# A change to a kernel

A Trainium2 kernel in raw Bass. Each change is traced through the code before it is run; then its result is given, and at the end why.

## The inputs

From the reference program:

~~~python
kernel_name = 'mk_gps_d1_gnn_r8_e2f42a'
~~~

The reference program's inputs, by name, type and shape:

~~~text
x: float32 [6250, 256]
src: int32 [200000]
dst: int32 [200000]
L0_gnn_W0: float32 [256, 256]
L0_gnn_b0: float32 [256]
L0_gnn_g0: float32 [256]
L0_gnn_beta0: float32 [256]
L0_gnn_W1: float32 [256, 256]
L0_gnn_b1: float32 [256]
L0_gnn_g1: float32 [256]
L0_gnn_beta1: float32 [256]
L0_mix_w_qkv: float32 [1536, 256]
L0_mix_w_out: float32 [256, 512]
L0_mix_b_out: float32 [256]
L0_ffn_Wr: float32 [256, 8]
L0_ffn_br: float32 [8]
L0_ffn_W1: float32 [8, 256, 512]
L0_ffn_b1: float32 [8, 512]
L0_ffn_W2: float32 [8, 512, 256]
L0_ffn_b2: float32 [8, 256]
L0_ffn_gamma: float32 [256]
L0_ffn_beta: float32 [256]
~~~

## The kernel

This version passes the check below. Parts that the changes do not touch are left out, as marked.

~~~python
from contextlib import ExitStack
import concourse.bass as bass
from concourse import mybir
F32 = mybir.dt.float32
F16 = mybir.dt.float16
BF16 = mybir.dt.bfloat16
I32 = mybir.dt.int32
U16 = mybir.dt.uint16
ALU = mybir.AluOpType
ACT = mybir.ActivationFunctionType
AX = mybir.AxisListType
P = 128
N = 6250
E = 200000
D = 256
DC = D // P
NT = 50
LAST = N // P
RB = LAST + 1
EC = 1564
NP = NT // 2
XW = 2 * D + 2
# ... lines 23 to 25 left out
NE, F = 8, 512
# ... lines 27 to 29 left out
CAP = float(-(-N * 5 // (4 * NE)))
LG_W = 11
W = 1 << LG_W
LG_P = 7
LG_I = LG_W + LG_P
# ... lines 35 to 44 stand in the diff
HEAVY = NT - 1
HALF = NT // 2
# ... lines 47 to 58 stand in the diff
ROUNDS = 2 * LG_P
ROW_WINDOWS, FIRST_TICK, TICKS = 10, 11, LG_W * (LG_W + 1) // 2
NORM_AT = {TICKS - (ROW_WINDOWS - 1 - w) * 16 // 3: w for w in range(ROW_WINDOWS)}
WINDOWS = [2] * ROW_WINDOWS + [0, 3, 0, 3, 1, 3, 1, 3, 2, 3, 3, 3, 3, 2]
BLOCKS = [-(-EC // (1 << k)) for k in range(LG_W + 1)]
BODY, EDGE = 1536, 32
assert BODY % 512 == 0 and EC > BODY and EC <= BODY + EDGE and EC % 4 == 0
WSTART = [sum(WINDOWS[:w]) for w in range(len(WINDOWS) + 1)]
# ... lines 67 to 89 stand in the diff
    return AHEAD_AT + m * (AHEAD_END - AHEAD_AT) // len(AHEAD)
AHEAD_LAST = [max(ahead_group(m) for m, (k, cb) in enumerate(AHEAD) if k == n) for n in range(7)]
SLAB_AT = {**{AHEAD_AT - 4 + k: k for k in range(4)}, **{AHEAD_LAST[k] + 2: 4 + k for k in range(4)}}
assert len(SLAB_AT) == 8 and max(SLAB_AT) < STEPS // 4
REST_AT = 200
# ... lines 95 to 97 left out
class Chain:
    def __init__(self, eng, sem):
        self.eng, self.sem, self.n, self.at = eng, sem, 0, 0
    def link(self, ins):
        ins.then_inc(self.sem, 1)
        self.n += 1
        self.eng.wait_ge(self.sem, self.at + self.n)
        if not isinstance(self.at, int):
            self.eng.nop(nofuse=True)
# ... lines 107 to 112 left out
        self.at, self.n = 0, first + count * links
# ... lines 114 to 129 left out
def gps_layer(nc, x, src, dst, w0, b0, g0, be0, w1, b1, g1, be1, wq, wkv, wo, bo,
              wr, br, fw1, fb1, fw2, fb2, ga, be, out):
    ctx = ExitStack()
    with ctx:
        def sb(name, shape, dt=F32):
            return ctx.enter_context(nc.sbuf_tensor(name, shape, dt))
        def sem(name):
            return ctx.enter_context(nc.semaphore(name))
# ... lines 138 to 144 left out
        outer = sb("outer", [P, NT * XW // 2])
        xn = sb("xn", [P, NT * D])
        tabs = sb("tabs", [P, NT * XW // 2])
        ringf = sb("ring", [P, NT * P])
        big = sb("big", [P, 4096])
# ... lines 150 to 168 left out
        fvec = sb("out_vectors", [P, 2 * D])
# ... lines 170 to 173 left out
        xs, res = outer[:, 0:NT * D], tabs[:, 0:NT * D]
        xtab = [b[:, :].bitcast(F16).rearrange("p (t c) -> p t c", c=XW) for b in (tabs, outer)]
        mean_acc = val[:, :].bitcast(F32)[:, 0:2 * D]
        e_src, e_dst = xn[:, 0:EC].bitcast(I32), xn[:, EC:2 * EC].bitcast(I32)
        e_t1, e_t2 = xn[:, 2 * EC:3 * EC].bitcast(I32), xn[:, 3 * EC:4 * EC].bitcast(I32)
        sort = [ringf[:, 0:W], ringf[:, W:2 * W]]
        zero_t = ringf[:, 6144:6208].bitcast(F16)
        chunk1 = ringf[:, 6208:6224]
        shift = ringf[:, 6272:6400]
        sgn = small[:, 302:304]
# ... lines 184 to 190 stand in the diff
        chunk_end = outer[:, 12032:12049]
        chunk_end_q = outer[:, 12052:12069]
# ... lines 193 to 209 stand in the diff
        eq = tabs[:, 6144:6144 + W // 2 + 1].bitcast(F16)
        quarter = tabs[:, 7200:7200 + W // 2].bitcast(F16)
        last = tabs[:, 8224:8224 + W // 2].bitcast(F16)
        vh = tabs[:, 9248:9248 + W // 2].bitcast(F16)
        r_first, r_eq = tabs[0:1, 10272:10400], tabs[0:1, 10400:10529]
# ... lines 215 to 217 left out
        h_cell, h_node, h_tmp, h_part = (heavy[:, n:n + 1].bitcast(I32) for n in (1, 2, 3, 4))
# ... lines 219 to 231 left out
        g_s = big[:, 0:512]
        gw = [big[:, 512:1024], big[:, 1024:1536]]
        gvec = [(big[:, 1536:1792], big[:, 1792:2048]), (big[:, 2048:2304], big[:, 2304:2560])]
        fw1_in, fw2_in = ringf[:, 0:2048], ringf[:, 2048:4096]
        w1p = big[:, 0:2048].bitcast(F16).rearrange("p (h c) -> p h c", h=2)
        w2p = big[:, 2048:4096].bitcast(F16).rearrange("p (h c) -> p h c", h=2)
        xfp = xtab[1]
        hid = [ringf[:, 4096 + n * 512:4096 + (n + 1) * 512] for n in range(2)]
        hp = ringf[:, 0:2048].bitcast(F16).rearrange("p (s h c) -> p s h c", s=4, h=2)
        gab, beb = fvec[:, 0:D], fvec[:, D:2 * D]
        brow = [big[:, 2560:2816], big[:, 2816:3072]]
# ... lines 243 to 249 stand in the diff
        slab_a = [outer[:, n * 1600:(n + 1) * 1600].bitcast(F16).rearrange("p (c r) -> p c r", r=P) for n in range(4)]
        rest_a = [outer[:, 6400 + n * 64:6464 + n * 64].bitcast(F16) for n in range(4)]
        iota_b = small[:, 50:100]
        mean_all, var_all = mv[:, 0:NT], mv[:, NT:2 * NT]
        mean_s, mean_row = ringf[:, 0:D], ringf[0:1, D:2 * D]
        ps = ctx.enter_context(nc.psum_tensor("banks", [P, 4096], F32))
        bank = [ps[:, n * 512:(n + 1) * 512] for n in range(8)]
# ... lines 257 to 275 left out
        def two(ap):
# ... lines 277 to 283 left out
        s_const = sem("constants")
# ... lines 285 to 289 left out
        s_dec, s_conv = sem("key_fields"), sem("key_fields_as_f16")
        s_first, s_firstp, s_diff = sem("first_steps"), sem("first_steps_shifted"), sem("field_differences")
        s_past, s_piece, s_ready = sem("chunks_past"), sem("piece_product"), sem("piece_ready")
        s_upto, s_uptop, s_ends = sem("cells_reached"), sem("cell_ends_product"), sem("cell_ends")
        s_hot, s_step, s_free = sem("one_hots"), sem("steps_done"), sem("cell_banks_free")
# ... lines 295 to 297 left out
        s_dve = sem("dve_chain")
# ... lines 299 to 355 left out
        def _(sp):
            sp.dma_start(e_src, src).then_inc(s_edges, 16)
            sp.dma_start(e_dst, dst).then_inc(s_edges, 16)
# ... lines 359 to 365 left out
            for l, (w, g, b, r) in enumerate(((w0, g0, be0, b0), (w1, g1, be1, b1))):
                sp.dma_start(gw[l].rearrange("p (c e) -> p c e", c=DC), w.rearrange("(c p) e -> p c e", p=P)).then_inc(s_w, 16)
                sp.dma_start(gvec[l][0], g.to_broadcast([P, D])).then_inc(s_w, 16)
                sp.dma_start(gvec[l][1], b.to_broadcast([P, D])).then_inc(s_w, 16)
                sp.dma_start(brow[l], r.to_broadcast([P, D])).then_inc(s_w, 16)
            sp.dma_start(borow, bo).then_inc(s_w, 16)
# ... lines 372 to 374 left out
            sp.dma_start(rests.rearrange("(b p) c -> p b c", p=P), zero_t.unsqueeze(1).to_broadcast([P, RB, P])).then_inc(s_zeroed, 16)
# ... lines 376 to 378 left out
            def xT_pair(p):
                sp.dma_start(two(xT[p % 2]), xt_out[p * 2 * P:(p + 1) * 2 * P, :].rearrange("(t p) d -> p t d", p=P)).then_inc(s_xtin[p % 2], 16)
            def x_pair(p):
                sp.dma_start(two(xin[p % 2]), x[p * 2 * P:(p + 1) * 2 * P, :].rearrange("(t p) d -> p t d", p=P)).then_inc(s_xin[p % 2], 16)
            sp.wait_ge(s_conv, 3)
# ... lines 384 to 401 left out
            def spill_pair(p):
                sp.wait_ge(s_oa, p + 1)
                sp.dma_start(spill[p * 2 * P:(p + 1) * 2 * P, :].rearrange("(t p) d -> p t d", p=P),
                             two(xin[p % 2])).then_inc(s_spill[p % 2], 16)
            def write_table(l, p):
                sp.wait_ge(s_lo[l], p + 1)
                sp.dma_start(table[l][bass.ds(p * 2 * P, 2 * P), :].rearrange("(t p) c -> p t c", p=P),
                             xtab[l][:, bass.ds(p * 2, 2), 0:2 * D]).then_inc(s_tab[l], 16)
            def slab_ahead(k):
                tile_of, h = k // 2, k % 2
                if k == 0:
                    sp.wait_ge(s_ready, len(PB) - 1)
# ... lines 414 to 426 left out
            for n in range(NG):
# ... lines 428 to 436 left out
                    sp.wait_ge(s_spill[p % 2], p // 2 * 16)
                    x_pair(p)
                if n in WRITE_AT:
                    write_table(0, WRITE_AT[n])
# ... lines 441 to 448 stand in the diff
                for q in range(tiles):
                    for h in range(2):
                        slot, k = q * 2 + h, q * 2 + h
                        if l == 1:
# ... lines 453 to 458 left out
                        rows = bass.ds((p * 2 + q) * P, P)
# ... lines 460 to 465 left out
            for n in range(2):
                sp.wait_ge(s_held[n], 16 * sum(k % 2 == n for k in range(G // CW)))
            sp.wait_ge(s_hcell, 16)
            sp.wait_ge(s_step, STEPS)
# ... lines 470 to 477 left out
            sp.dma_start(gab, ga.to_broadcast([P, D])).then_inc(s_fvec, 16)
            sp.dma_start(beb, be.to_broadcast([P, D])).then_inc(s_fvec, 16)
# ... lines 480 to 491 left out
            _, chosen = nc.values_load_multi_w_load_instructions(small[0:1, 64:66].bitcast(I32), engines=(mybir.EngineType.SP,),
                                                                 min_val=0, max_val=NE - 1)
            for k, v in enumerate(chosen):
                sp.dma_start(fw1_in[:, k * 1024:(k + 1) * 1024].rearrange("p (c f) -> p c f", c=DC),
                             fw1[bass.ds(v, 1), :, :].rearrange("o (c p) f -> p (o c) f", p=P)).then_inc(s_fw1, 16)
                sp.dma_start(small[:, 80 + 4 * k:84 + 4 * k], fb1[bass.ds(v, 1), :, :].rearrange("o p c -> p (o c)")).then_inc(s_fw1, 16)
            for k, v in enumerate(chosen):
                sp.dma_start(fw2_in[:, k * 1024:(k + 1) * 1024].rearrange("p (c f) -> p c f", c=F // P),
                             fw2[bass.ds(v, 1), :, :].rearrange("o (c p) f -> p (o c) f", p=P)).then_inc(s_fw2, 16)
                sp.dma_start(b2two[:, k * D:(k + 1) * D], fb2[bass.ds(v, 1), :].to_broadcast([P, D])).then_inc(s_fw2, 16)
# ... lines 502 to 509 left out
        def _(pool):
            ch = Chain(pool, s_pre)
            pool.memset(zero_t, 0.0).then_inc(s_zt, 1)
            for b in range(2):
                pool.iota(sort[b].bitcast(I32)[:, EC:W], [[1, W - EC]], base=0, channel_multiplier=W - EC).then_inc(s_padk, 1)
            pool.iota(h_part, [[0, 1]], base=0, channel_multiplier=1 << CB_SH).then_inc(s_const, 1)
            ch.link(pool.memset(small[:, :], 0.0))
            pool.iota(iota_b, [[1, NT]], base=0, channel_multiplier=0, allow_small_or_imprecise_dtypes=True).then_inc(s_const, 1)
            pool.iota(h_step, [[NCB, NRG - 1]], base=NCB, channel_multiplier=0, allow_small_or_imprecise_dtypes=True).then_inc(s_const, 1)
            pool.memset(ones[:, :], 1.0).then_inc(s_const, 1)
            pool.memset(ones_b[:, :], 1.0).then_inc(s_const, 1)
# ... lines 521 to 523 left out
            pool.affine_select(out=ident[:, :], in_=ident[:, :], compare_op=ALU.not_equal, fill=1.0, base=0,
                               pattern=[[-1, P]], channel_multiplier=1).then_inc(s_const, 1)
            pool.affine_select(out=valid[:, :], in_=valid[:, :], compare_op=ALU.is_ge, fill=0.0, base=N - LAST * P - 1,
                               pattern=[[0, 1]], channel_multiplier=-1).then_inc(s_const, 1)
            pool.affine_select(out=shift, in_=shift, compare_op=ALU.not_equal, fill=1.0, base=1,
                               pattern=[[-1, P]], channel_multiplier=1).then_inc(s_const, 1)
            pool.iota(sgn[:, 0:1].bitcast(I32), [[0, 1]], base=0, channel_multiplier=1).then_inc(s_const, 1)
# ... lines 531 to 539 stand in the diff
            pool.wait_ge(s_zeroed, 16)
            pool.wait_ge(s_ends, 1)
            for g in range(G):
                if g == REST_AT:
                    pool.wait_ge(s_heavy, 1)
                    pool.indirect_dma_start(rest, bass.IndirectOffsetOnAxis(ap=h_cell, axis=0), hval[:, 0:1], None).then_inc(s_hcell, 16)
                end, = loaded(nc, ends[:, g:g + 1], mybir.EngineType.Pool, STEPS)
                pool.wait_ge(s_step, end)
# ... lines 548 to 553 left out
            def heavy_rows(l):
                pool.wait_ge(s_tab[l], NP * 16)
                pool.indirect_dma_start(xtab[l][:, HEAVY, 0:2 * D], None, table[l],
                                        bass.IndirectOffsetOnAxis(ap=h_node, axis=0)).then_inc(s_hrow[l], 16)
# ... lines 558 to 570 left out
            def residual_beta(p):
                pool.tensor_tensor(two(tile(res, p * 2, 2)), two(tile(res, p * 2, 2)), both(beb), op=ALU.add).then_inc(s_resb, 1)
# ... lines 573 to 586 left out
            with pool.Fori(0, NP) as p:
                pool.tensor_tensor(two(tile(xn, p * 2, 2)), two(tile(xn, p * 2, 2)), both(b2row), op=ALU.add).then_inc(s_xfb, 1)
        @block.scalar
        def _(act):
            act.wait_ge(s_const, CONSTS)
            def norm(t):
                act.activation(tile(xn, t), tile(xs, t), ACT.Identity, bias=nmr[:, t:t + 1], scale=rstd[:, t:t + 1]).then_inc(s_nrm, 1)
            def mix_xT(t):
# ... lines 595 to 598 left out
                act.activation(xT[t % 2][:, 0:D], bank[6][:, 0:D], ACT.Copy).then_inc(s_mxT, 1)
# ... lines 600 to 644 left out
            for n in range(ROUNDS):
                to = sort[1 - home[n]]
                if n % 2 == 0:
                    d, r = 1 << n // 2, min(4 << n // 2, P)
                    for h in range(2):
                        half = slice(h * W // 2, (h + 1) * W // 2)
                        act.wait_ge(s_turned, 2 * n + 1 + h)
                        act.activation(signed(to[:, half], d, r)[0], signed(ps[:, half], d, r)[0], ACT.Copy, scale=-1.0).then_inc(s_evict, 1)
                else:
                    act.wait_ge(s_turned, 2 * n + 1)
                    act.activation(to[:, 0:W // 2], ps[:, 0:W // 2], ACT.Copy).then_inc(s_evict, 1)
                w = ROW_WINDOWS + n
                window(w)
                if n < ROUNDS - 1:
# ... lines 659 to 666 stand in the diff
            kv_stds(ROW_WINDOWS + ROUNDS - 1)
            act.activation(hkeys, sort[home[ROUNDS]], ACT.Copy).then_inc(s_conv, 1)
            for g in range(G):
                b, c = g // CW % 2, g % CW
                act.wait_ge(s_done, g + 1)
                if c == 0 and g >= 2 * CW:
                    act.wait_ge(s_held[b], g // (2 * CW) * 16)
                rg, cb = g // NCB, g % NCB - c
                q = min(GR // P, RB - rg * (GR // P))
                cell_bank = bank[(g + 1) % NBK][:, 0:q * P]
                act.activation(held[:, b, 0:q, c, :], cell_bank.rearrange("p (q r) -> p q r", r=P), ACT.Copy, scale=0.25).then_inc(s_cell, 1)
                act.activation(cell_bank, cell_bank, ACT.Copy, scale=0.0).then_inc(s_free, 1)
# ... lines 679 to 682 left out
            def table_high(l, p):
                act.activation(xtab[l][:, bass.ds(p * 2, 2), 0:D], two(tile(xn, p * 2, 2)), ACT.Copy,
                               scale=scale_c[:, l:l + 1]).then_inc(s_hi, 1)
            def zT(l, p, b):
# ... lines 687 to 692 left out
                act.activation(xTs[b][:, 0, :], bank[4 + b], ACT.Copy, scale=zsc[:, l:l + 1]).then_inc(s_zc[l], 1)
            def h_rows(l, p, b):
                act.wait_ge(s_h[l], p + 1)
                act.nop(nofuse=True)
                act.activation(tile(xn, p * 2, 2), bank[6 + b], ACT.Copy, scale=fsc[:, 12 + l:13 + l]).then_inc(s_hc[l], 1)
# ... lines 698 to 705 left out
            def xfT(p):
                act.wait_ge(s_ft, p + 1)
                act.activation(xfp[:, p * 2:p * 2 + 2, 0:D], two(bank[XF_BANKS[p % 3]]), ACT.Copy, scale=X_SCALE).then_inc(s_fc, 1)
# ... lines 709 to 755 left out
            for k in range(2):
                act.activation(w1p[:, 0, k * 1024:(k + 1) * 1024], fw1_in[:, k * 1024:(k + 1) * 1024], ACT.Copy,
                               scale=fsc[:, 0:1]).then_inc(s_w1h, 1)
            for k in range(2):
                act.wait_ge(s_w2t, k + 1)
                act.activation(w2p[:, 0, k * 1024:(k + 1) * 1024], fw2_in[:, k * 1024:(k + 1) * 1024], ACT.Copy).then_inc(s_w2h, 1)
            act.activation(small[:, 316:317], small[:, 317:318], ACT.Gelu)
            def gelus(g, nt, before):
                w = nt * P
                for j in range(FJ):
# ... lines 766 to 770 left out
                    act.activation(hid[j % 2][:, 0:w], bank[4 + j % 4][:, 0:w], ACT.Gelu,
                                   bias=small[:, 80 + j:81 + j], scale=fsc[:, 10:11]).then_inc(s_gelu, 1)
# ... lines 773 to 778 left out
                    act.activation(hp[:, j % 4, 0, 0:w], hid[j % 2][:, 0:w], ACT.Copy, scale=fsc[:, 2:3]).then_inc(s_hhi, 1)
# ... lines 780 to 791 left out
        def _(pe):
            mm = pe.matmul
            PARTS = ((0, 0), (0, 1), (1, 0))
            pe.wait_ge(s_const, CONSTS)
# ... lines 796 to 850 left out
            mm(bank[6][:, 0:1], shift, chunk_end[:, CH:CH + 1], start=True, stop=True).then_inc(s_firstp, 1)
            dots_to(NT)
            mm(bank[7], zeros[:, 0:P], zeros, start=False, stop=True).then_inc(s_dots, 1)
            def piece_part(q, j):
                n = PB[q + 1] - PB[q]
                pe.wait_ge(s_past, q * (CH + 1) + j + 1)
# ... lines 857 to 875 left out
            pe.wait_ge(s_ends, 1)
# ... lines 877 to 879 left out
            m.then_inc(s_free, NBK)
# ... lines 881 to 901 left out
            def run_turn(n):
                pe.wait_ge(s_run, n + 1)
                if n == 0:
                    pe.wait_ge(s_conv, 5)
# ... lines 906 to 915 left out
            def weight_scales():
# ... lines 917 to 922 left out
                mm(bank[5][:, 2:4], ones[0:1, :], fsc[0:1, 8:10], start=True, stop=True).then_inc(s_scall, 1)
# ... lines 924 to 928 left out
            def expert_scales():
                pe.wait_ge(s_scrow, 2)
                mm(bank[7][:, 384:387], ones[0:1, :], fsc[0:1, 0:3], start=True, stop=True)
                mm(bank[7][:, 387:390], ones[0:1, :], fsc[0:1, 5:8], start=True, stop=True).then_inc(s_scall, 1)
            def out_product(p, q):
# ... lines 934 to 937 left out
                    else:
                        pe.wait_ge(s_oa, p)
                    pe.wait_ge(s_xtin[p % 2], 16 * (p // 2 + 1))
                for c in range(DC):
# ... lines 942 to 952 stand in the diff
                    pe.wait_ge(s_oa, NP)
                    pe.wait_ge(s_ready, len(PB) - 1)
                if cb == k % 2 * HALF:
                    pe.wait_ge(s_slab[0][k % 4], 16 * (k // 4 + 1) * (k % 2 + 1))
                o, a = bank[4 + k // 2], slab_a[k % 4][:, cb % HALF, :]
                mm(o[:, 0:D + 1], a, xtab[0][:, cb, D:2 * D + 1], start=cb == 0, stop=False, skip_group_check=True)
                m = mm(o[:, 0:D], a, xtab[0][:, cb, 0:D], start=False, stop=False, skip_group_check=True)
                if cb in (HALF - 1, HEAVY - 1):
                    m.then_inc(s_half[0], 1)
            q = -1
            for n in range(NG):
                t0 = n * 4
# ... lines 965 to 981 stand in the diff
                        if n == first_n + 1:
                            pe.wait_ge(s_ready, piece)
                            pe.wait_ge(s_oa, sum(o < n for o in OUT_AT))
                        piece_part(piece, n - first_n - 1)
                if n in (M_AT, M_AT + 6):
                    m_products((n - M_AT) // 6)
                if n == M_AT + 12:
                    g_products()
                if n in (HEAVY_AT + 1, HEAVY_AT + 7, HEAVY_AT + 13, HEAVY_AT + 19):
                    run_turn((n - HEAVY_AT) // 6)
# ... lines 992 to 1001 left out
            pe.wait_ge(s_free, NBK + G)
# ... lines 1003 to 1057 left out
            for t in range(4):
                mm(bank[4 + t][:, 0:D + 1], rest_a[t], xtab[0][:, HEAVY, D:2 * D + 1], start=False, stop=False, skip_group_check=True)
                mm(bank[4 + t][:, 0:D], rest_a[t], xtab[0][:, HEAVY, 0:D], start=False, stop=True, skip_group_check=True).then_inc(s_ahead, 1)
# ... lines 1061 to 1126 left out
            mm(bank[4][0:1, 0:D], valid[:, :], tile(xn, LAST), start=False, stop=True).then_inc(s_mean, 1)
# ... lines 1128 to 1134 left out
            mm(bank[6][:, 0:NE], ones[0:1, :], br_s[:, :], start=False, stop=True).then_inc(s_lg, 1)
# ... lines 1136 to 1179 left out
        @block.vector
        def _(dve):
            ch = Chain(dve, s_dve)
            link = ch.link
            dve.wait_ge(s_const, CONSTS)
# ... lines 1185 to 1198 stand in the diff
            link(dve.tensor_scalar(sgn[:, 0:1], sgn[:, 1:2], -2.0, 1.0, op0=ALU.mult, op1=ALU.add))
            link(dve.tensor_scalar(sgn[:, 1:2], sgn[:, 1:2], 2.0, -1.0, op0=ALU.mult, op1=ALU.add))
            cur = 0
            def stage_of(j):
                nonlocal cur
                a = sort[cur].rearrange("p (n t d) -> p n t d", t=2, d=1 << j)
                o = sort[1 - cur].rearrange("p (n t d) -> p n t d", t=2, d=1 << j)
                dve.tensor_tensor(o[:, :, 0, :], a[:, :, 0, :], a[:, :, 1, :], op=ALU.min)
                ins = dve.tensor_tensor(o[:, :, 1, :], a[:, :, 0, :], a[:, :, 1, :], op=ALU.max)
                cur = 1 - cur
                return ins
            def row_stage(j, lg):
# ... lines 1211 to 1217 left out
                at, to = sort[cur], sort[1 - cur]
# ... lines 1219 to 1223 left out
                cur = 1 - cur
# ... lines 1225 to 1230 left out
            def row_turns(lg):
# ... lines 1232 to 1236 left out
                fours = parents // 2
                at, to = sort[cur], sort[1 - cur]
# ... lines 1239 to 1251 left out
                cur = 1 - cur
# ... lines 1253 to 1272 left out
            def centre_kv():
# ... lines 1274 to 1277 left out
                dve.tensor_tensor(wg, wg, small[:, 0:32].unsqueeze(2).to_broadcast([P, 32, DH]), op=ALU.add).then_inc(s_wc, 1)
                dve.memset(zeros, 0.0).then_inc(s_wc, 1)
                link(dve.memset(dots_s, 0.0))
            def kv_norms(w):
# ... lines 1282 to 1292 left out
                for t in range(WSTART[w], WSTART[w + 1]):
# ... lines 1294 to 1296 left out
                    dve.tensor_tensor(kg, kg, msc[:, k:k + 8].unsqueeze(2).to_broadcast([P, 8, DH]), op=ALU.mult).then_inc(s_kn, 1)
# ... lines 1298 to 1325 left out
            for n in range(ROUNDS):
# ... lines 1327 to 1342 left out
                else:
# ... lines 1344 to 1347 left out
                    ins = dve.tensor_tensor(o[:, W // 2:W], to[:, 0:W // 2], ps[:, W // 2:W], op=ALU.max)
# ... lines 1349 to 1353 left out
                        link(ins)
                if n < ROUNDS - 1:
                    ins.then_inc(s_rows, 1)
            link(ins)
# ... lines 1358 to 1371 stand in the diff
                dve.wait_ge(s_conv, n + 2)
                if a < 2:
# ... lines 1374 to 1380 stand in the diff
            link(dve.tensor_copy(chunk_end[:, 0:1], bank[6][:, 0:1]))
            def chunks_past(q, j):
                n = PB[q + 1] - PB[q]
                if j == 0 and q:
                    dve.wait_ge(s_piece, q)
                    link(dve.tensor_scalar(chunk_end_q, chunk_end, float(-PB[q]), None, op0=ALU.add))
                of = chunk_end_q if q else chunk_end
                dve.tensor_scalar(past[:, j, 0:n], iota16[:, 0:n], of[:, j:j + 1], None, op0=ALU.is_ge).then_inc(s_past, 1)
# ... lines 1389 to 1405 stand in the diff
                chunks_past(0, j)
            for k in range(CH):
                ins = dve.tensor_scalar(upto[:, k, 0:G], iota16[:, 0:G], cell_of[:, k:k + 1], None, op0=ALU.is_ge)
# ... lines 1409 to 1417 stand in the diff
                    src_d = bank[7][h * DH:(h + 1) * DH, :].rearrange("p (q d) -> p q d", d=P)[:, :, h * DH:(h + 1) * DH]
                    dst_d = dots_s[h * DH:(h + 1) * DH, :].rearrange("p (q d) -> p q d", d=P)[:, :, h * DH:(h + 1) * DH]
                    ins = dve.tensor_copy(dst_d, src_d)
                    if h == 0:
# ... lines 1422 to 1429 left out
            def runs(n):
                if n == 0:
# ... lines 1432 to 1434 left out
                    dve.tensor_tensor(eq[:, 1:W], hkeys[:, 1:W], hkeys[:, 0:W - 1], op=ALU.is_equal).then_inc(s_run, 1)
                    return
                dve.wait_ge(s_runt, n)
                if n == 1:
                    link(dve.tensor_copy(r_first, bank[7][0:1, 0:P]))
                    dve.tensor_tensor(r_eq[:, 1:P], r_first[:, 1:P], bank[7][0:1, P:2 * P - 1], op=ALU.is_equal).then_inc(s_run, 1)
# ... lines 1441 to 1450 left out
                else:
# ... lines 1452 to 1456 left out
                    dve.tensor_reduce(heavy[:, 5:6], h_b, axis=AX.X, op=ALU.add)
# ... lines 1458 to 1460 left out
                    link(dve.tensor_reduce(hk, h_a, axis=AX.X, op=ALU.max))
                    hki, h_n, h_g, h_c = hk.bitcast(I32), small[:, 284:285], small[:, 285:286], small[:, 298:299]
                    link(dve.tensor_scalar(h_tmp, hki, CELL_SH, 1023, op0=ALU.arith_shift_right, op1=ALU.bitwise_and))
                    link(dve.tensor_copy(h_n, h_tmp))
                    link(dve.tensor_scalar(h_f, h_step, h_n, None, op0=ALU.is_le))
# ... lines 1466 to 1472 stand in the diff
                    link(dve.scalar_tensor_tensor(h_n, h_g, float(-NCB), h_n, op0=ALU.mult, op1=ALU.add))
                    link(dve.tensor_scalar(h_tmp, hki, KC_SH, P - 1, op0=ALU.arith_shift_right, op1=ALU.bitwise_and))
                    link(dve.tensor_copy(h_c, h_tmp))
                    link(dve.scalar_tensor_tensor(h_n, h_n, float(P), h_c, op0=ALU.mult, op1=ALU.add))
                    dve.tensor_copy(h_node, h_n).then_inc(s_heavy, 1)
            def weights_max(n):
# ... lines 1479 to 1483 left out
                dve.tensor_reduce(to, part, axis=AX.X, op=ALU.max, apply_absolute_value=True).then_inc(s_wred, 1)
            def scale_rows(mx, to, back):
# ... lines 1486 to 1489 left out
                dve.tensor_scalar(back.bitcast(I32), mxi, -float(14 << 23), None, op0=ALU.add).then_inc(s_scrow, 1)
            def row_maxima(mx, count):
                link(dve.tensor_reduce(mx, bank[7][0:1, 0:count * P].rearrange("o (n p) -> o n p", p=P), axis=AX.X, op=ALU.max))
            def expert_maxima():
                dve.wait_ge(s_wred, 10)
                dve.tensor_reduce(small[:, 44:46], fw_max.rearrange("p (n h) -> p n h", h=4), axis=AX.X, op=ALU.max).then_inc(s_wred, 1)
# ... lines 1496 to 1506 left out
            def weight_scales():
# ... lines 1508 to 1523 left out
                bits = small[:, 42:43].bitcast(I32)
# ... lines 1525 to 1559 left out
            def table0(p):
# ... lines 1561 to 1564 left out
                dve.scalar_tensor_tensor(xtab[0][:, p * 2:p * 2 + 2, D:2 * D], rows, scale_c[:, 0:1],
                                         xtab[0][:, p * 2:p * 2 + 2, 0:D], op0=ALU.mult, op1=ALU.subtract).then_inc(s_lo[0], 1)
            def beside_steps(n):
                for first_n, piece in PIECE_AT.items():
                    if 0 <= n - first_n <= CH:
                        chunks_past(piece, n - first_n)
                    if n == first_n + CH + 7:
                        piece_rows(piece)
                if n == M_AT - 1:
                    dots_diagonal()
                if n in (M_AT + 5, M_AT + 11):
                    m_copy((n - M_AT) // 6)
                if n == M_AT + 17:
                    g_copy()
                if n >= HEAVY_AT and (n - HEAVY_AT) % 6 == 0 and n <= HEAVY_AT + 24:
                    runs((n - HEAVY_AT) // 6)
                if n == SCALES_AT:
                    weight_scales()
                if n - 7 in OUT_AT:
                    mixed(OUT_AT[n - 7])
# ... lines 1585 to 1607 stand in the diff
                dve.scalar_tensor_tensor(xtab[l][:, bass.ds(p * 2, 2), D:2 * D], two(tile(xn, p * 2, 2)), scale_c[:, l:l + 1],
                                         xtab[l][:, bass.ds(p * 2, 2), 0:D], op0=ALU.mult, op1=ALU.subtract).then_inc(s_lo[l], 1)
            for n in range(2):
                dve.wait_ge(s_spill[n], sum(p % 2 == n for p in range(NP)) * 16)
            dve.wait_ge(s_step, STEPS)
            dve.wait_ge(s_cell, G)
# ... lines 1614 to 1636 left out
            def z_low(l, p, b):
                dve.wait_ge(s_zc[l], p + 1)
                dve.nop(nofuse=True)
                dve.scalar_tensor_tensor(xTs[b][:, 1, :], bank[4 + b], zsc[:, l:l + 1], xTs[b][:, 0, :],
                                         op0=ALU.mult, op1=ALU.subtract).then_inc(s_zl[l], 1)
# ... lines 1642 to 1683 left out
            def xfT_low(p):
                dve.wait_ge(s_fc, p + 1)
                dve.scalar_tensor_tensor(xfp[:, p * 2:p * 2 + 2, D:2 * D], two(bank[XF_BANKS[p % 3]]), X_SCALE,
                                         xfp[:, p * 2:p * 2 + 2, 0:D], op0=ALU.mult, op1=ALU.subtract).then_inc(s_fl, 1)
            def last_pairs():
# ... lines 1689 to 1704 left out
                dve.tensor_tensor(two(tile(xn, q * 2, 2)), two(tile(xn, q * 2, 2)), both(gvec[1][1]), op=ALU.add).then_inc(s_gb[1], 1)
# ... lines 1706 to 1766 left out
            def softmax(src_ap, dst_ap, n):
                link(dve.tensor_reduce(one, src_ap, axis=AX.X, op=ALU.max))
                dve.tensor_scalar(w8, src_ap, one, None, op0=ALU.subtract).then_inc(s_exin, 1)
# ... lines 1770 to 1793 left out
            dve.tensor_scalar(w8, ones[:, 0:NE], small[:, 63:64], small[:, 62:63], op0=ALU.mult, op1=ALU.subtract).then_inc(s_exin, 1)
# ... lines 1795 to 1801 left out
            for k in range(2):
                cols = slice(k * 1024, (k + 1) * 1024)
                dve.wait_ge(s_w1h, k + 1)
                dve.scalar_tensor_tensor(w1p[:, 1, cols], fw1_in[:, cols], fsc[:, 0:1], w1p[:, 0, cols],
                                         op0=ALU.mult, op1=ALU.subtract).then_inc(s_w1l, 1)
# ... lines 1807 to 1810 left out
            for k in range(2):
                cols = slice(k * 1024, (k + 1) * 1024)
                dve.wait_ge(s_w2h, k + 1)
                dve.tensor_tensor(w2p[:, 1, cols], fw2_in[:, cols], w2p[:, 0, cols], op=ALU.subtract).then_inc(s_w2l, 1)
            link(dve.tensor_scalar(b2two[:, D:2 * D], b2two[:, D:2 * D], tw[1], None, op0=ALU.mult))
            dve.scalar_tensor_tensor(b2row, b2row, tw[0], b2two[:, D:2 * D], op0=ALU.mult, op1=ALU.add).then_inc(s_b2, 1)
# ... lines 1817 to 1849 left out
            def lows(g, nt, before):
                w = nt * P
                for j in range(FJ):
                    dve.wait_ge(s_hhi, g * FJ + j + 1)
                    dve.nop(nofuse=True)
                    dve.scalar_tensor_tensor(hp[:, j % 4, 1, 0:w], hid[j % 2][:, 0:w], fsc[:, 2:3], hp[:, j % 4, 0, 0:w],
                                             op0=ALU.mult, op1=ALU.subtract).then_inc(s_hlo, 1)
# ... lines 1857 to 1899 left out
~~~

## The check

Each version is built for the chip and then run in the instruction-level simulator with its race detector on. The run must end, and the outputs must be finite and agree with the reference within bounds. A version can fail by a data race, a semaphore race, a deadlock, NaN or inf, wrong values, a read of memory that it has not written, or a refusal by the build. The simulator fills memory that was never written with NaN and refuses most reads of bytes that still belong to an earlier tile. The race detector takes semaphore waits and drains, with what follows from them, as order. Queue order serves between TensorE's matmuls and transposes, except in the row-tile case below; on another engine it does not order a compute instruction's write after an earlier compute instruction's read, whatever the distance. It also counts as data races, when nothing orders them, two engines on one PSUM bank and 32-partition quadrant, reads included; two matmuls from different row tiles of one tiling mode into one bank and quadrant; and two Pool instructions in which different Q7 cores both read or both write the same 16 partitions, the cores being counted from each operand's start partition. A wait on an engine's compute instruction covers its earlier compute instructions. Most reads of SBUF or PSUM bytes last written under another tensor's name are refused, padding included.

## Change 1, to the kernel above

~~~diff
--- before.py
+++ after.py
@@ -35,10 +35,11 @@
 MARK = 1 << 30
 ROW_SH, COL_SH, CB_SH = 20, 13, 7
 GR = 512
+HR = GR // 2
 NRG = -(-RB * P // GR)
 NCB = RB
 G = NRG * NCB
-CELL_SH, KC_SH = 16, 9
+CELL_SH, HALF_SH, KC_SH = 16, 15, 8
 PAD_NODE = NRG * GR
 PADKEY = MARK | (G + 1) << CELL_SH
 CELLS = RB << ROW_SH
@@ -47,12 +48,11 @@
 CH = W // P
 NCH = -(-E // P)
 CONSTS = 14 + 8
-STEPS = -(-(NCH + G - 1) // 4) * 4
+STEPS = -(-(NCH + 2 * G - 1) // 8) * 8
 NG = STEPS // 4
-PB = [0, 128, 512, 1024, 1536, 2048, STEPS]
+PB = [0, 128, 512, 1024, 1536, 2048, 2560, STEPS]
 CW = 7
 NBK = 4
-RSLOTS = 12
 IOTA = 640
 assert W * P >= P * EC and RB <= 49 and G + 1 < 1 << 10 and NCB % CW == 0 and G < IOTA
 assert NP % 4 == 1 and NP > 9 and RB == NT - 1 and N <= NCB * P and PAD_NODE >= RB * P
@@ -67,23 +67,23 @@
 assert WSTART[-1] == NT and len(WINDOWS) == ROW_WINDOWS + ROUNDS
 def window_of(t):
     return next(w for w in range(len(WINDOWS)) if t < WSTART[w + 1])
-def loaded(nc, ap, engine, most):
+def loaded(nc, ap, engine, most, least=1):
     return nc.values_load_multi_w_load_instructions(
-        ap, engines=(engine,), min_val=1, max_val=most,
+        ap, engines=(engine,), min_val=least, max_val=most,
         skip_runtime_bounds_check_because="one plus a cell's number, or a count of steps: both from the staircase")[1]
 def windows_before(w):
     return sum(n > 0 for n in WINDOWS[:w])
-M_AT, HEAVY_AT, SCALES_AT = 2, 26, 132
-OUT_AT = {**{140 + 8 * i: i for i in range(10)}, **{260 + 8 * i: 10 + i for i in range(11)},
-          **{388 + 8 * i: 21 + i for i in range(4)}}
-TABLE_AT = {142 + 11 * i: i for i in range(NP)}
+M_AT, HEAVY_AT, SCALES_AT = 2, 26, 124
+OUT_AT = {**{130 + 10 * i: i for i in range(9)}, **{256 + 10 * i: 9 + i for i in range(9)},
+          **{384 + 10 * i: 18 + i for i in range(7)}}
+TABLE_AT = {184 + 14 * i: i for i in range(NP)}
 PIECE_AT = {PB[q] // 4 - (31 if q < len(PB) - 2 else 88): q for q in range(1, len(PB) - 1)}
 assert len(OUT_AT) == len(TABLE_AT) == NP and max(TABLE_AT) + 2 < NG
 SPILL_AT = {n + 9: p for n, p in OUT_AT.items()}
 XIN_AT = {n + 13: p + 2 for n, p in OUT_AT.items() if p + 2 < NP}
 XT_AT = {n + 4: p + 2 for n, p in OUT_AT.items() if p + 2 < NP}
 WRITE_AT = {n + 2: p for n, p in TABLE_AT.items()}
-AHEAD_AT, AHEAD_END = 456, 546
+AHEAD_AT, AHEAD_END = 586, 706
 AHEAD = [(k, cb) for k in range(7) for cb in range(*((0, 25) if k % 2 == 0 else (25, 49)))]
 ROW0_STORES = NCB // CW
 def ahead_group(m):
@@ -184,7 +184,7 @@
         iota16 = val[:, 0:IOTA]
         ones16, minus64 = val[:, IOTA:IOTA + 1], val[0:1, 656:784]
         place = val[0:1, 784:792].bitcast(U16)
-        iota_c = outer[:, 12704:12768].bitcast(F16).rearrange("p (c u) -> p c u", u=2)
+        iota_c = outer[:, 12768:12832].bitcast(F16).rearrange("p (c u) -> p c u", u=2)
         field_i = [None, ringf[:, 2 * W:3 * W].bitcast(I32), outer[:, 7616:9664].bitcast(I32)]
         fields = outer[:, 0:3456].bitcast(F16).rearrange("p (a k e) -> p a k e", a=3, e=P)
         diff = outer[:, 4352:7616].bitcast(F16).rearrange("p (a k e) -> p a k e", a=3, e=P)
@@ -193,17 +193,16 @@
         cell_of = outer[:, 12072:12088]
         past = outer[:, 0:4352].bitcast(F16).rearrange("p (k t) -> p k t", t=512)
         upto = ringf[:, 0:5120].bitcast(F16).rearrange("p (k g) -> p k g", g=IOTA)
-        row_v = outer[:, 7616:8640].rearrange("p (b t) -> p b t", b=2)
+        row_v = [outer[:, n:n + 512].bitcast(F16).rearrange("p (t u) -> p t u", u=2) for n in (7616, 8128)]
         col_v = [outer[:, n:n + 512].bitcast(F16).rearrange("p (t u) -> p t u", u=2) for n in (8640, 11520)]
-        cell1 = outer[0:1, 9664:10176].bitcast(U16).rearrange("p (b t) -> p b t", b=2)
         ends = outer[0:1, 10176:10496].bitcast(U16)
-        step_bank = outer[0:1, 12384:12640].bitcast(U16)
-        words = outer[0:1, 12640:12704].bitcast(U16).rearrange("p (b t) -> p b t", b=2)
+        cellx = fvec[0:1, D:2 * D].bitcast(U16)
+        gates = outer[0:1, 12384:12512].bitcast(U16).rearrange("p (b t) -> p b t", b=2)
+        fours = outer[0:1, 12512:12576].bitcast(U16)
+        words = outer[0:1, 12640:12768].bitcast(I32).rearrange("p (b t) -> p b t", b=2)
         xin = [outer[:, 10496 + n * 512:10496 + (n + 1) * 512] for n in range(2)]
-        hot_c = [v.bitcast(F16).rearrange("p (k c) -> p k c", k=8) for v in (ringf[:, 0:512], ringf[:, 512:1024], fvec[:, 0:512])]
-        hot_r = [ringf[:, 1024 + n * 256:1280 + n * 256].bitcast(F16) for n in range(6)]
-        hot_r += [outer[:, 9152 + n * 256:9408 + n * 256].bitcast(F16) for n in range(2)]
-        hot_r += [outer[:, 12096:12352].bitcast(F16)] + [big[:, 3328 + n * 256:3584 + n * 256].bitcast(F16) for n in range(3)]
+        hot_c = [v.bitcast(F16).rearrange("p (k c) -> p k c", k=8) for v in (ringf[:, 0:512], ringf[:, 512:1024], ringf[:, 2048:2560])]
+        hot_r = [v.bitcast(F16).rearrange("p (k r) -> p k r", k=8) for v in (ringf[:, 1024:2048], outer[:, 9152:10176], big[:, 3072:4096])]
         held = ringf[:, 2560:6144].bitcast(F16).rearrange("p (b q c r) -> p b q c r", b=2, q=GR // P, r=P)
         hkeys = tabs[:, 0:W]
         h_a, h_b = tabs[:, 2048:4096], tabs[:, 4096:6144]
@@ -243,7 +242,7 @@
         b2two = xT[0][:, :]
         gwp = [w.bitcast(F16).rearrange("p (h c) -> p h c", h=2) for w in gw]
         bparts = [brow[l].bitcast(BF16) for l in range(2)]
-        borow, b2row = big[0:1, 3072:3328], b2two[:, 0:D]
+        borow, b2row = fvec[0:1, 0:D], b2two[:, 0:D]
         stage = [big[:, 3328:3840], big[:, 0:512]]
         xTs = [t[:, :].bitcast(F16).rearrange("p (h c) -> p h c", h=2) for t in xT]
         slab = [ringf[:, n * 1600:(n + 1) * 1600].bitcast(F16).rearrange("p (c r) -> p c r", r=P) for n in range(4)]
@@ -441,8 +440,8 @@
                 if n * 4 == PB[q + 1]:
                     q += 1
                     sp.wait_ge(s_ready, q + 1)
-                u = n * 4 + 3 - PB[q]
-                cell, = loaded(nc, cell1[:, q % 2, u:u + 1], mybir.EngineType.SP, G + 1)
+                u = n - PB[q] // 4
+                cell, = loaded(nc, gates[:, q % 2, u:u + 1], mybir.EngineType.SP, G + 2)
                 sp.wait_ge(s_free, cell)
                 sp.sem_inc(s_gate, 1)
             def load_slabs(l, p, tiles=2):
@@ -531,9 +530,9 @@
             pool.memset(eps_c[:, :], EPS).then_inc(s_const, 1)
             pool.iota(iota16, [[1, IOTA]], base=0, channel_multiplier=0, allow_small_or_imprecise_dtypes=True).then_inc(s_const, 1)
             pool.memset(ones16, 1.0).then_inc(s_const, 1)
-            pool.memset(minus64, -64.0).then_inc(s_const, 1)
+            pool.memset(minus64, -32.0).then_inc(s_const, 1)
             for n in range(8):
-                pool.memset(place[:, n:n + 1], 4 ** n).then_inc(s_const, 1)
+                pool.memset(place[:, n:n + 1], 8 ** (n % 4)).then_inc(s_const, 1)
             pool.iota(chunk1, [[1, CH]], base=1, channel_multiplier=CH, allow_small_or_imprecise_dtypes=True).then_inc(s_const, 1)
             pool.wait_ge(s_dots, NT + 1)
             pool.memset(quarter, 0.25).then_inc(s_junk, 1)
@@ -659,8 +658,8 @@
                     kv_stds(w)
             assert normed == NT
             act.wait_ge(s_nrm, NT)
-            act.activation(iota_c.rearrange("p c u -> p (c u)"), iota16[:, 0:P], ACT.Copy, scale=0.5).then_inc(s_conv, 1)
-            for n, (a, scale) in enumerate(((0, 1.0), (2, 64.0), (1, 0.5))):
+            act.activation(iota_c.rearrange("p c u -> p (c u)"), iota16[:, 0:P], ACT.Copy, scale=0.25).then_inc(s_conv, 1)
+            for n, (a, scale) in enumerate(((0, 1.0), (2, 32.0), (1, 0.25))):
                 act.wait_ge(s_dec, n + 1)
                 act.activation(fields[:, a, 1:CH + 1, :], (sort[1 - home[ROUNDS]].bitcast(I32) if a == 0 else field_i[a]).rearrange("p (k e) -> p k e", e=P),
                                ACT.Copy, scale=scale).then_inc(s_conv, 1)
@@ -942,11 +941,6 @@
                     mm(bank[6][:, q * D:(q + 1) * D], xT[p % 2][:, (q * DC + c) * P:(q * DC + c + 1) * P],
                        g_s[:, c * D:(c + 1) * D], start=c == 0, stop=False)
                 mm(bank[6][:, q * D:(q + 1) * D], ones[0:1, :], borow, start=False, stop=True).then_inc(s_op, 1)
-            def banks_of_steps(at):
-                if at.shape[-1] == 2:
-                    at = at.bitcast(I32)
-                return nc.values_load_multi_w_load_instructions(
-                    at, engines=(mybir.EngineType.PE,), skip_runtime_bounds_check_because="used under masks of two bits alone")[1][0]
             def ahead(k, cb):
                 if k == 0 and cb == 0:
                     pe.wait_ge(s_lo[0], NP)
@@ -965,17 +959,15 @@
                 if t0 == PB[q + 1]:
                     q += 1
                     pe.wait_ge(s_ready, q + 1)
-                if t0 % 16 == 0:
+                if t0 % 8 == 0:
                     u = (t0 - PB[q]) // 8
-                    word = banks_of_steps(words[:, q % 2, u:u + min(16, STEPS - t0) // 8])
+                    word, = loaded(nc, words[:, q % 2, u:u + 1], mybir.EngineType.PE, 8 ** 8 - 1, 0)
+                    pe.wait_ge(s_hot, n // 2 + 1)
                 pe.wait_ge(s_gate, n + 1)
-                pe.wait_ge(s_hot, n + 1)
                 for t in range(t0, t0 + 4):
-                    k, j = divmod(t % 16, 5)
-                    if j == 0 and k:
-                        word = word >> 10
-                    at = (word & (NBK - 1 << 2 * j)) * (512 >> 2 * j)
-                    mm(ps[:, bass.ds(at, 512)], hot_c[t // 8 % 3][:, t % 8, :], hot_r[t % RSLOTS],
+                    k = t % 8
+                    at = (word % 8 if k == 0 else word // 8 ** k % 8 if k < 7 else word // 8 ** k) * HR
+                    mm(ps[:, bass.ds(at, HR)], hot_c[t // 8 % 3][:, k, :], hot_r[t // 8 % 3][:, k, :],
                        start=False, stop=False, skip_group_check=True).then_inc(s_step, 1)
                 for first_n, piece in PIECE_AT.items():
                     if 0 <= n - first_n - 1 <= CH:
@@ -1185,14 +1177,17 @@
             dve.wait_ge(s_edges, 32)
             k0 = sort[0].bitcast(I32)
             dve.tensor_scalar(e_t1, e_src, 9, None, op0=ALU.arith_shift_right)
-            link(dve.tensor_scalar(e_t2, e_dst, KC_SH, None, op0=ALU.logical_shift_left))
+            link(dve.tensor_scalar(e_t2, e_dst, CB_SH, CELL_SH, op0=ALU.arith_shift_right, op1=ALU.logical_shift_left))
             link(dve.scalar_tensor_tensor(e_t2, e_t1, float(NCB << CELL_SH), e_t2, op0=ALU.mult, op1=ALU.add))
-            link(dve.scalar_tensor_tensor(e_t1, e_src, GR - 1, e_t2, op0=ALU.bitwise_and, op1=ALU.bitwise_or))
+            link(dve.tensor_scalar(e_t1, e_dst, P - 1, KC_SH, op0=ALU.bitwise_and, op1=ALU.logical_shift_left))
+            link(dve.scalar_tensor_tensor(e_t2, e_t1, MARK, e_t2, op0=ALU.bitwise_or, op1=ALU.bitwise_or))
+            link(dve.tensor_scalar(e_t1, e_src, HR, HALF_SH - 8, op0=ALU.bitwise_and, op1=ALU.logical_shift_left))
+            link(dve.scalar_tensor_tensor(e_t2, e_src, HR - 1, e_t2, op0=ALU.bitwise_and, op1=ALU.bitwise_or))
             dve.wait_ge(s_padk, 2)
             for b in range(2):
                 pads = sort[b].bitcast(I32)[:, EC:W]
                 dve.tensor_scalar(pads, pads, PADKEY, None, op0=ALU.bitwise_or)
-            link(dve.tensor_scalar(k0[:, 0:EC], e_t1, MARK, None, op0=ALU.bitwise_or))
+            link(dve.tensor_tensor(k0[:, 0:EC], e_t1, e_t2, op=ALU.bitwise_or))
             sg = sgn[:, 0:1].bitcast(I32)
             link(dve.tensor_scalar(sg, sg, 1, None, op0=ALU.bitwise_and))
             link(dve.tensor_copy(sgn[:, 1:2], sg))
@@ -1358,14 +1353,14 @@
             assert cur == home[ROUNDS]
             ki = sort[cur].bitcast(I32)
             dve.wait_ge(s_nrm, NT)
-            dve.tensor_scalar(sort[1 - cur].bitcast(I32), ki, GR - 1, None, op0=ALU.bitwise_and).then_inc(s_dec, 1)
-            dve.tensor_scalar(field_i[2], ki, CELL_SH, 1023, op0=ALU.arith_shift_right, op1=ALU.bitwise_and).then_inc(s_dec, 1)
+            dve.tensor_scalar(sort[1 - cur].bitcast(I32), ki, HR - 1, None, op0=ALU.bitwise_and).then_inc(s_dec, 1)
+            dve.tensor_scalar(field_i[2], ki, HALF_SH, 2047, op0=ALU.arith_shift_right, op1=ALU.bitwise_and).then_inc(s_dec, 1)
             dve.tensor_scalar(field_i[1], ki, KC_SH, P - 1, op0=ALU.arith_shift_right, op1=ALU.bitwise_and).then_inc(s_dec, 1)
             dve.memset(fields[:, :, 0, :], 0.0)
             dve.memset(fields[:, :, CH + 1, :], 0.0)
             dve.wait_ge(s_dec, 3)
             last_cells = field_i[2].rearrange("p (k e) -> p k e", e=P)[:, :, P - 1]
-            dve.tensor_copy(cell_of, last_cells)
+            dve.tensor_scalar(cell_of, last_cells, -1.0, 0.5, op0=ALU.add, op1=ALU.mult)
             dve.tensor_tensor(chunk_end[:, 1:CH + 1], last_cells, chunk1, op=ALU.add).then_inc(s_first, 1)
             kv_norms(ROW_WINDOWS + ROUNDS - 1)
             for n, a in enumerate((0, 2, 1)):
@@ -1374,7 +1369,7 @@
                     ins = dve.tensor_tensor(diff[:, a, :, :], fields[:, a, 1:CH + 2, :], fields[:, a, 0:CH + 1, :], op=ALU.subtract)
                 else:
                     dve.tensor_copy(diff[:, a, 0, :], fields[:, a, 1, :])
-                    dve.scalar_tensor_tensor(diff[:, a, 1:CH + 1, :], fields[:, a, 2:CH + 2, :], 64.0, fields[:, a, 1:CH + 1, :],
+                    dve.scalar_tensor_tensor(diff[:, a, 1:CH + 1, :], fields[:, a, 2:CH + 2, :], 32.0, fields[:, a, 1:CH + 1, :],
                                              op0=ALU.add, op1=ALU.subtract)
             ins.then_inc(s_diff, 1)
             dve.wait_ge(s_firstp, 1)
@@ -1389,17 +1384,21 @@
             def piece_rows(q):
                 n = PB[q + 1] - PB[q]
                 dve.wait_ge(s_piece, q + 1)
-                dve.tensor_copy(row_v[:, q % 2, 0:n], bank[4][:, 0:n])
-                dve.tensor_scalar(col_v[q % 2][:, 0:n, :], bank[5][:, 0:n].unsqueeze(2).to_broadcast([P, n, 2]), -64.0 * PB[q], None,
+                dve.tensor_copy(row_v[q % 2][:, 0:n, :], bank[4][:, 0:n].unsqueeze(2).to_broadcast([P, n, 2]))
+                dve.tensor_scalar(col_v[q % 2][:, 0:n, :], bank[5][:, 0:n].unsqueeze(2).to_broadcast([P, n, 2]), -32.0 * PB[q], None,
                                   op0=ALU.add)
-                ins = dve.scalar_tensor_tensor(cell1[:, q % 2, 0:n], iota16[0:1, 0:n], PB[q] + 1.0, bank[6][0:1, 0:n],
-                                         op0=ALU.add, op1=ALU.subtract)
-                link(ins)
-                link(dve.tensor_scalar(step_bank[:, 0:n], cell1[:, q % 2, 0:n], NBK - 1, None, op0=ALU.bitwise_and))
-                eights = step_bank[:, 0:n].rearrange("p (w k) -> p w k", k=8)
+                cells = cellx[:, 0:n]
+                link(dve.scalar_tensor_tensor(cells, iota16[0:1, 0:n], PB[q] + 2.0, bank[6][0:1, 0:n], op0=ALU.add, op1=ALU.subtract))
+                link(dve.tensor_scalar(gates[:, q % 2, 0:n // 4], cells.rearrange("p (g k) -> p g k", k=4)[:, :, 3], 1, None,
+                                       op0=ALU.logical_shift_right))
+                link(dve.tensor_scalar(cells, cells, 2 * NBK - 1, None, op0=ALU.bitwise_and))
+                eights = cells.rearrange("p (w k) -> p w k", k=8)
                 link(dve.tensor_tensor(eights, eights, place.unsqueeze(1).to_broadcast([1, n // 8, 8]), op=ALU.mult))
                 with nc.allow_low_precision(reason="whole numbers below 2 ** 16"):
-                    dve.tensor_reduce(words[:, q % 2, 0:n // 8], eights, axis=AX.X, op=ALU.add).then_inc(s_ready, 1)
+                    link(dve.tensor_reduce(fours[:, 0:n // 4], cells.rearrange("p (w k) -> p w k", k=4), axis=AX.X, op=ALU.add))
+                halves = fours[:, 0:n // 4].rearrange("p (w h) -> p w h", h=2)
+                dve.scalar_tensor_tensor(words[:, q % 2, 0:n // 8], halves[:, :, 1], 8.0 ** 4, halves[:, :, 0],
+                                         op0=ALU.mult, op1=ALU.add).then_inc(s_ready, 1)
                 dve.wait_ge(s_ready, q + 1)
             dve.wait_ge(s_conv, 5)
             for j in range(CH + 1):
@@ -1409,9 +1408,9 @@
             ins.then_inc(s_upto, 1)
             piece_rows(0)
             dve.wait_ge(s_uptop, 1)
-            dve.scalar_tensor_tensor(ends[:, 0:512], iota16[0:1, 0:512], 1.0, bank[1][0:1, :], op0=ALU.add, op1=ALU.add)
-            dve.scalar_tensor_tensor(ends[:, 512:G], iota16[0:1, 512:G], 1.0, bank[2][0:1, 0:G - 512],
-                                     op0=ALU.add, op1=ALU.add).then_inc(s_ends, 1)
+            dve.scalar_tensor_tensor(ends[:, 0:512], iota16[0:1, 1:513], 2.0, bank[1][0:1, :], op0=ALU.mult, op1=ALU.add)
+            dve.scalar_tensor_tensor(ends[:, 512:G], iota16[0:1, 513:G + 1], 2.0, bank[2][0:1, 0:G - 512],
+                                     op0=ALU.mult, op1=ALU.add).then_inc(s_ends, 1)
             def dots_diagonal():
                 dve.wait_ge(s_dots, NT + 1)
                 for h in range(2):
@@ -1466,7 +1465,8 @@
                     link(dve.tensor_reduce(h_g, h_f, axis=AX.X, op=ALU.add))
                     link(dve.tensor_copy(h_cell, h_g))
                     link(dve.tensor_scalar(h_cell, h_cell, 2 + 2 * CB_SH, None, op0=ALU.logical_shift_left))
-                    link(dve.tensor_scalar(h_tmp, hki, GR - P, CB_SH, op0=ALU.bitwise_and, op1=ALU.logical_shift_left))
+                    link(dve.tensor_scalar(h_tmp, hki, HR - P, CB_SH, op0=ALU.bitwise_and, op1=ALU.logical_shift_left))
+                    link(dve.scalar_tensor_tensor(h_cell, hki, 1 << HALF_SH, h_cell, op0=ALU.bitwise_and, op1=ALU.bitwise_or))
                     link(dve.scalar_tensor_tensor(h_cell, hki, P - 1, h_cell, op0=ALU.bitwise_and, op1=ALU.bitwise_or))
                     link(dve.tensor_tensor(h_cell, h_cell, h_tmp, op=ALU.bitwise_or))
                     link(dve.tensor_tensor(h_cell, h_cell, h_part, op=ALU.bitwise_or))
@@ -1585,23 +1585,21 @@
                 if n in TABLE_AT:
                     table0(TABLE_AT[n])
             q = 0
-            for t in range(STEPS):
-                if t % 4 == 0:
-                    if t == PB[q + 1]:
-                        q += 1
-                    beside_steps(t // 4)
-                u = t - PB[q]
-                if t % 8 == 0:
-                    if t >= 24:
-                        dve.wait_ge(s_step, t - 16)
-                    dve.tensor_tensor(hot_c[t // 8 % 3].rearrange("p k (c u) -> p k c u", u=2),
-                                      iota_c.unsqueeze(1).to_broadcast([P, 8, P // 2, 2]),
-                                      col_v[q % 2][:, u:u + 8, :].unsqueeze(2).to_broadcast([P, 8, P // 2, 2]), op=ALU.is_equal)
-                if t % 4 == 0 and t >= RSLOTS:
-                    dve.wait_ge(s_step, t - RSLOTS + 4)
-                ins = dve.tensor_scalar(hot_r[t % RSLOTS], iota16[:, 0:GR], row_v[:, q % 2, u:u + 1], None, op0=ALU.is_equal)
-                if t % 4 == 3:
-                    ins.then_inc(s_hot, 1)
+            for t in range(0, STEPS, 8):
+                if t == PB[q + 1]:
+                    q += 1
+                beside_steps(t // 4)
+                beside_steps(t // 4 + 1)
+                u, b = t - PB[q], t // 8 % 3
+                if t >= 24:
+                    dve.wait_ge(s_step, t - 16)
+                dve.tensor_tensor(hot_c[b].rearrange("p k (c u) -> p k c u", u=2),
+                                  iota_c.unsqueeze(1).to_broadcast([P, 8, P // 2, 2]),
+                                  col_v[q % 2][:, u:u + 8, :].unsqueeze(2).to_broadcast([P, 8, P // 2, 2]), op=ALU.is_equal)
+                dve.tensor_tensor(hot_r[b].rearrange("p k (r u) -> p k r u", u=2),
+                                  iota16[:, 0:HR].rearrange("p (r u) -> p r u", u=2).unsqueeze(1).to_broadcast([P, 8, HR // 2, 2]),
+                                  row_v[q % 2][:, u:u + 8, :].unsqueeze(2).to_broadcast([P, 8, HR // 2, 2]),
+                                  op=ALU.is_equal).then_inc(s_hot, 1)
             def table_low(l, p):
                 dve.wait_ge(s_hi, p + 1)
                 dve.nop(nofuse=True)
~~~

### Trace

1. Diff in order:
- Constants: HR=256, HALF_SH=15, KC_SH=8, STEPS, PB, RSLOTS gone.
- `loaded` gains `least`; the OUT/TABLE/SCALES/AHEAD schedules move.
- iota_c, row_v, cellx (in fvec), gates, fours, words, hot_c, hot_r and borow are placed anew.
- SP gate reads `gates`; Pool constants become -32 and 8**(n%4); ACT scales become 0.25 and 32.
- PE loads one word per 8 steps, waits s_hot per pair and writes 256 columns.
- DVE: key build, field decode, cell_of, piece_rows, ends, heavy bits, paired hot loop.

2. Counts. RB=49, NRG=13, G=637, NCH=1563. STEPS=ceil((1563+1273)/8)*8=2840 and NG=710. PB differences are 128, 384, 512, 512, 512, 512, 280, all multiples of 8. PIECE_AT starts are 1, 97, 225, 353, 481, 552; rows come 23 groups later, the last at 575. Pieces begin use at 32, 128, 256, 384, 512, 640, all after their rows.

3. Key bits. Row 0-7, column 8-14, half 15, cell 16-25, MARK 30. `e_t2=(dst>>7)<<16`, plus rg*49<<16: multiples of 65536 up to about 2^26, exact in fp32. `(src & 256) << 7` lands on bit 15. Each rewrite of e_t1 or e_t2 follows a link. Can pads disturb order? Pad low bits reach 61951, which sets bit 15, so the pads built from `PADKEY` have half-cells 1276 or 1277, still above every real one (1273) and inside mask 2047. Closed.

4. Exactness. 32*1277=40864 is a multiple of 32 with an 11-bit quotient, so the f16 fields hold it, as does the difference plus 32. The column part is at most 31.75 < 32, so a wrong cell never aliases; near zero, quarters are exact in f16. The largest delta stays under 65504. `minus64` is -32 and the offset is `-32.0 * PB[q]`, both matching.

5. Ends. A cell g finishes with half-cell 2g+1, after 2(g+1)+m steps, m being the chunks whose last half is at most 2g+1. `cell_of=(last-1)*0.5` gives that comparison; iota[g+1]*2 gives the rest. The slice 513:638 has 125 elements, as ends[512:637]. For g=636: 1274+1562=2836, within STEPS.

6. Gates and banks. cells = t+2-count = hc+2. The gate is (hc+2)>>1 = g+1, the old meaning. The low three bits times 256 give bank (g+1)%4 and half hc&1, matching ACT's `bank[(g + 1) % NBK]`. At t=2839, chunk count 1564 and hc=1275: gate 638, allowed by G+2, and s_free reaches 641. Can that gate starve? It needs 634 freed cells; ends[633] is at most 2830, already passed by group 708. Pad counts landing in bank 2 come after cell 633 is freed, and no held cell follows there. Within a group of 4 steps g rises by at most 2, so four banks suffice.

7. Words. u16 products are at most 7*512; a sum of four is at most 4095; h1*4096+h0 is at most 16777215, exact in fp32, stored as I32. On PE, `word // 8 ** k % 8` for k=7 omits the modulus and is at most 7 given the bound 8**8-1. The address tops at 2048 columns, and no output straddles a bank.

8. Memory. outer holds 12850 words. hot_r[1] 9152:10176, ends to 10496, xin to 11520, col_v[1] to 12032, chunk_end, chunk_end_q and cell_of to 12088, gates 12384:12512 (2x128 u16), fours 12512:12576 (128 u16), words 12640:12768 (2x64 I32), iota_c 12768:12832. No overlap. hot_c[2] is at ringf 2048:2560 and hot_r[0] at 1024:2048, below held. borow in fvec columns 0:256 and cellx in 256:512 are disjoint. Does the gab DMA overrun borow? SP waits `s_step, STEPS` first, while the last out product ends at group 445. Other users of 3072:3328 in hidden lines cannot be judged.

9. First writes of the hot buffers. ringf held upto, read by PE: DVE waits s_uptop before the loop. field_i[2] and the sort buffers, read by ACT, are covered by `dve.wait_ge(s_conv, 5)`.

10. Ring reuse. t=24 reuses slot 0 (steps 0-7) after s_step>=8; t=48 after 32, with its previous user at 24-31; the last, t=2832, waits for 2816 and its slot held 2808-2815. PE waits `s_hot, n // 2 + 1` on even groups: 355 at n=708, and DVE increments 355 times. Closed.

11. piece_rows reuse. cellx in-place steps are linked. gates of piece q-2 were read by SP before s_gate, then PE's s_step, then DVE's wait; words by PE before its steps; row_v by DVE ops whose s_hot was consumed before those steps. fours is guarded by the closing s_ready wait, which also covers row_v and col_v before the hot ops.

12. Does pairing deadlock? DVE runs beside_steps(n+1) before the hots of n. m_copy at 7 and 13 needs PE at 2 and 8; g_copy at 19 needs 14; runs at 32 needs run_turn at 27; piece_rows needs group first+17 at first+23. mixed at OUT+7 has hots through OUT+5, and the next xT load at OUT+4 bounds the product's place, though the call itself is left out. SCALES_AT=124 is even, so its pair base is itself. Hidden calls remain a residual.

13. Bank 6 sharing. OUT windows 130-217, 256-343 and 384-451 (mixed included) avoid 225-248, 353-376, 481-504 and 552-575. Table p is at 184+14p: p=9 at 310 after mixed 263, p=24 at 520 after 451. Ahead starts at 586, after 520 and 575; slab_a overlays past and waits s_ready 7, which is the count of pieces. Slab groups 582-585, 604 and later stay below 710.

14. Heavy cell. Key bit 15 goes to address bit 15, key bit 7 to bit 14, the column comes by KC_SH=8; together these equal the old two-bit field. Links separate the in-place operations.

15. Operands. hot_r uses [P,8,128,2] for all three, like hot_c, all in SBUF from partition 0; PSUM is the only PSUM input in each piece_rows op. Bitwise ops stay on integer data.

16. Nothing printed fails. The riskiest new access is the paired hot_r overwrite, closed by `dve.wait_ge(s_step, t - 16)`; next come the last pad-cell gates, closed by step 6's count of freed cells. Hidden schedule calls leave some doubt. The forecast is a pass.

Verdict before the run: it passes the check (chance of passing: 82 in 100).

### Result

The version passed the check.

## Why change 1 passed

A near version failed with a data race:

~~~text
RaceCondition: Single-core race (core 0)
WRITE(xn) without proper synchronization with prior op READ(xn) which is DVE instruction #3, but this WRITE is only synchronized with DVE instructions through #2.
Prior Instruction I-49117 : DVE TensorScalarPtr wait:S[dve_chain]>=1 out=[dt.int32@xn_set+4692:[[12800, 128], [1, 1564]]] in=[dt.int32@xn_set+3128:[[12800, 128], [1, 1564]], 3211264, dt.int32@xn_set+4692:[[12800, 128], [1, 1564]]] op0=AluOpType.mult reverse0=False op1=AluOpType.add reverse1=False apply_transpose=False is_tensor_scalar_addr=False is_scalar_tensor_tensor=True is_tensor_tensor_scan=False negate_second_output=False 
[cut]
~~~

From that version to this one:

~~~diff
--- before.py
+++ after.py
@@ -74,5 +74,5 @@
 def windows_before(w):
     return sum(n > 0 for n in WINDOWS[:w])
-M_AT, HEAVY_AT, SCALES_AT = 2, 26, 170
+M_AT, HEAVY_AT, SCALES_AT = 2, 26, 124
 OUT_AT = {**{130 + 10 * i: i for i in range(9)}, **{256 + 10 * i: 9 + i for i in range(9)},
           **{384 + 10 * i: 18 + i for i in range(7)}}
@@ -1179,7 +1179,7 @@
             dve.tensor_scalar(e_t1, e_src, 9, None, op0=ALU.arith_shift_right)
             link(dve.tensor_scalar(e_t2, e_dst, CB_SH, CELL_SH, op0=ALU.arith_shift_right, op1=ALU.logical_shift_left))
-            dve.scalar_tensor_tensor(e_t2, e_t1, float(NCB << CELL_SH), e_t2, op0=ALU.mult, op1=ALU.add)
+            link(dve.scalar_tensor_tensor(e_t2, e_t1, float(NCB << CELL_SH), e_t2, op0=ALU.mult, op1=ALU.add))
             link(dve.tensor_scalar(e_t1, e_dst, P - 1, KC_SH, op0=ALU.bitwise_and, op1=ALU.logical_shift_left))
-            dve.scalar_tensor_tensor(e_t2, e_t1, MARK, e_t2, op0=ALU.bitwise_or, op1=ALU.bitwise_or)
+            link(dve.scalar_tensor_tensor(e_t2, e_t1, MARK, e_t2, op0=ALU.bitwise_or, op1=ALU.bitwise_or))
             link(dve.tensor_scalar(e_t1, e_src, HR, HALF_SH - 8, op0=ALU.bitwise_and, op1=ALU.logical_shift_left))
             link(dve.scalar_tensor_tensor(e_t2, e_src, HR - 1, e_t2, op0=ALU.bitwise_and, op1=ALU.bitwise_or))
~~~

The weak spot is the key build, which writes the scratch `e_t1` three times on one engine. The multiply-add `link(dve.scalar_tensor_tensor(e_t2, e_t1, float(NCB << CELL_SH), ...))` reads `e_t1`, and the next instruction overwrites it from `e_dst`. `link` increments `s_dve` and waits, so the overwrite comes after the read.

The near version drops that `link`. Its message names the read as DVE instruction #3, I-49117: input at xn offset 3128 (2 × 1564, so `e_t1`), output at 4692 (`e_t2`), immediate 3211264 = 49 × 65536. The writer is cut off. It is likely the following `tensor_scalar(e_t1, e_dst, P - 1, KC_SH, ...)`, which is synchronised only through #2, the last linked instruction.

The second dropped `link`, on the `MARK` operation, leaves the same write-after-read before `tensor_scalar(e_t1, e_src, HR, ...)`. That pair was not run on its own.

The deciding rule is the check's: outside TensorE, queue order does not order a compute instruction's write after an earlier compute instruction's read. The message applies it. The near version also had `SCALES_AT` at 170; its message does not concern that, and the effect of that value alone was not run.

On a chip. No chip run of this version is shown, and a pass in the simulator leaves that open.

The trace in hindsight. The forecast was right. Step 3 decided the place that the near run exposes: "Each rewrite of e_t1 or e_t2 follows a link". Recounted, both rewrites of `e_t1` and the later ones of `e_t2` do follow a `link`. Step 10 closes the slot reuse: 355 increments of `s_hot`, and t = 2832 waits for 2816 while its slot last held 2808 to 2815. Step 16 ranked the `hot_r` overwrite as riskiest, whereas the near run broke in step 3's place. Step 8 left open other users of big 3072:3328, and step 12 the left-out schedule calls; the pass settles both for the simulator only.

To carry over. When a change lengthens a scratch computation on VectorE by rewriting a buffer that the previous instruction reads, check that the reader carries a completion wait before the rewrite, because there the check does not accept queue order for a compute instruction's write after an earlier compute instruction's read.
